# A change to a kernel

A Trainium2 kernel in raw Bass. Each change is traced through the code before it is run; then its result is given, and at the end why.

## The inputs

From the reference program:

~~~python
kernel_name = 'mk_conv_preact_d1_conv_nchw128_r2_c775bd'
_drawn_inputs = setup_inputs
def setup_inputs(seed: int=0):
    np.random.seed(seed)
    _w = jnp.asarray
    def _rec_inputs():
        import jax
        import jax.numpy as jnp
        _gk = jax.random.key(seed)
        x = -0.0002091 + 1 * jax.random.normal(jax.random.fold_in(_gk, 1), (32, 64, 56, 56), jnp.float32)
        return x
    x = _rec_inputs()
    def _L0_conv_setup():
        import jax, jax.numpy as jnp
        import numpy as np
        from jax import lax
        BN_EPS = 1e-05
        W_BITS = 8
        def quantize_weight(w, bits):
            qmax = 2.0 ** (bits - 1) - 1.0
            scale = jnp.max(jnp.abs(w)) / qmax
            wq = jnp.round(w / scale) * scale
            return w + lax.stop_gradient(wq - w)
        def conv3x3(x, w, b):
            y = lax.conv_general_dilated(x, w, window_strides=(1, 1), padding=((1, 1), (1, 1)), dimension_numbers=('NCHW', 'OIHW', 'NCHW'))
            return y + b[None, :, None, None]
        def batchnorm(x, gamma, beta):
            mu = jnp.mean(x, axis=(0, 2, 3), keepdims=True)
            var = jnp.var(x, axis=(0, 2, 3), keepdims=True)
            xhat = (x - mu) * lax.rsqrt(var + BN_EPS)
            return gamma[None, :, None, None] * xhat + beta[None, :, None, None]
        key = jax.random.key(seed)
        ks = jax.random.split(key, 5)
        N, C, H, W = (32, 64, 56, 56)
        x = jax.random.normal(ks[0], (N, C, H, W), dtype=jnp.float32)
        w1 = jax.random.normal(ks[1], (C, C, 3, 3), dtype=jnp.float32) * 0.05
        b1 = jax.random.normal(ks[2], (C,), dtype=jnp.float32) * 0.01
        w2 = jax.random.normal(ks[3], (C, C, 3, 3), dtype=jnp.float32) * 0.05
        b2 = jax.random.normal(ks[4], (C,), dtype=jnp.float32) * 0.01
        return {'x': x, 'w1': w1, 'b1': b1, 'gamma1': jnp.ones((C,), jnp.float32), 'beta1': jnp.zeros((C,), jnp.float32), 'w2': w2, 'b2': b2, 'gamma2': jnp.ones((C,), jnp.float32), 'beta2': jnp.zeros((C,), jnp.float32)}
    _L0_conv_all = _L0_conv_setup()
    _L0_conv_in = {k: v for k, v in _L0_conv_all.items() if k in ('w1', 'b1', 'gamma1', 'beta1', 'w2', 'b2', 'gamma2', 'beta2')}
    del _L0_conv_all
    return {'x': x, 'L0_conv_w1': _L0_conv_in['w1'], 'L0_conv_b1': _L0_conv_in['b1'], 'L0_conv_gamma1': _L0_conv_in['gamma1'], 'L0_conv_beta1': _L0_conv_in['beta1'], 'L0_conv_w2': _L0_conv_in['w2'], 'L0_conv_b2': _L0_conv_in['b2'], 'L0_conv_gamma2': _L0_conv_in['gamma2'], 'L0_conv_beta2': _L0_conv_in['beta2']}
def setup_inputs(seed=0):
    import zlib
    import numpy as np
    out = dict(_drawn_inputs(seed))
    spreads = {'L0_conv_gamma1': (1.0, 0.2),
     'L0_conv_beta1': (0.0, 0.1),
     'L0_conv_gamma2': (1.0, 0.2),
     'L0_conv_beta2': (0.0, 0.1)}
    factors = {}
    for name, (base, spread) in spreads.items():
        noise = np.random.default_rng([zlib.crc32(name.encode()), seed]).standard_normal(out[name].shape)
        drawn = base * np.exp(spread * noise) if base else spread * noise
        out[name] = jnp.asarray(drawn.astype(out[name].dtype))
    for name, factor in factors.items():
        out[name] = (out[name] * factor).astype(out[name].dtype)
    return out
~~~

## The kernel

This version passes the check below. Parts that the changes do not touch are left out, as marked.

~~~python
from contextlib import ExitStack
import concourse.bass as bass
from concourse import mybir
F32 = mybir.dt.float32
F16 = mybir.dt.float16
BF16 = mybir.dt.bfloat16
U32 = mybir.dt.uint32
ALU = mybir.AluOpType
ACT = mybir.ActivationFunctionType
AX = mybir.AxisListType
P = 128
BODY = 4
GN_EPS = 1e-5
BN_EPS = 1e-5
QMAX = 127.0
ROUND = 12582912.0
GN_SCALE = 512.0
BN_SCALE = 64.0
def conv_block_kernel(nc, x, w1, b1, g1, be1, w2, b2, g2, be2, out):
    NIMG, C, H, W = x.shape
    assert C == 64 and H % 2 == 0
    J = H // 2
    KB = J + 1
    PIX = J * W
    ROWS_PER_BANK = 7
    NCH = J // ROWS_PER_BANK
    CH = ROWS_PER_BANK * W
    NPAIR = NCH // 2
    HALF = 2 * ROWS_PER_BANK + 1
    DIRECT = (4, 1)
    assert NPAIR == 2 and J % (2 * ROWS_PER_BANK) == 0 and NIMG % BODY == 0 and CH <= 512
    RES = 20
    SPILL = NIMG - RES
    assert RES % BODY == 0 and SPILL % BODY == 0 and SPILL <= RES - 2 * BODY + BODY
    GRP = 2
    with ExitStack() as ctx:
        def sb(name, shape, dt):
            return ctx.enter_context(nc.sbuf_tensor(name, shape, dt))
        def psum(name, shape, dt):
            return ctx.enter_context(nc.psum_tensor(name, shape, dt))
        def sem(name):
            return ctx.enter_context(nc.semaphore(name))
        y1_spill = nc.dram_tensor("y1_spill", [SPILL, P, PIX], F32, kind="Internal").ap()
        y2_spill = nc.dram_tensor("y2_spill", [SPILL, C, H, W], F32, kind="Internal").ap()
        slots_sb = sb("slots_sb", [P, RES * J + 2, W], F32)
        xin = sb("xin", [P, 4 * J + 1, W], F32)
        act = sb("act", [P, 2, KB, W], F32)
# ... lines 48 to 54 left out
        assert cuts[-1] <= PIX
        part = lambda n: first_only[:, cuts[n]:cuts[n + 1]]
        wraw = part(0)
        wpad = part(1).bitcast(BF16)[0:C].rearrange("o (x y i) -> o x y i", x=3, y=5)
        wmat = [part(2).bitcast(BF16).rearrange("p (x r m) -> p x r m", x=3, r=2), sb("wmat2", [P, 3, 2, P], BF16)]
        same_channel = part(3)
        gn_avg = spare2[:, 0:P]
        ident = spare2[0:C, P:P + C // 2].bitcast(BF16)
        bn_avg = sb("bn_avg", [P, P], F32)
# ... lines 64 to 70 left out
        gn_tup = sb("gn_tup", [P, 2, 4, 6], F32)
        gn_mv = sb("gn_mv", [P, 2, 2], F32)
        gn_sq = sb("gn_sq", [P, 2], F32)
        gn_g = sb("gn_g", [P, 2, 2], F32)
        gn_var = sb("gn_var", [P, 2], F32)
        gn_sd = sb("gn_sd", [P, 2], F32)
        gn_tmp = sb("gn_tmp", [P, 4, 2], F32)
        gn_s_all = sb("gn_s_all", [P, NIMG], F32)
        gn_b_all = sb("gn_b_all", [P, NIMG], F32)
# ... lines 80 to 89 left out
        stat_ps = psum("stat_ps", [P, 512], F32)
# ... lines 91 to 106 left out
        gn_tuples = sem("gn_tuples")
        gn_step_a = sem("gn_step_a")
        gn_scale_ready = sem("gn_scale_ready")
        gn_moments = sem("gn_moments")
        gn_combined = sem("gn_combined")
        gn_step_b = sem("gn_step_b")
        gn_copied = sem("gn_copied")
        gn_var_ready = sem("gn_var_ready")
        gn_sd_ready = sem("gn_sd_ready")
        gn_coef_ready = sem("gn_coef_ready")
# ... lines 117 to 144 left out
        def odd_even(ap):
            return ap.rearrange("c (j h) w -> h c j w", h=2)
        def run_slots(eng, start, stop, body):
            n = (stop - start) // BODY
            if n >= 2 and (stop - start) % BODY == 0:
                with eng.Fori(0, n) as it:
                    for k in range(BODY):
                        body(it * BODY + (start + k), start + k)
            else:
                for i in range(start, stop):
                    body(i, i)
        def slot_row(slot, r):
            return slot * J + (1 if r >= SPILL else 0)
        def xin_rows(b, k0, k1):
            return slice(b * J + k0, b * J + k1)
        def image_of(q, r):
            return q if r < SPILL else q + SPILL if r < RES else q - RES + SPILL
# ... lines 162 to 168 left out
        EARLY = 7
        OWN = len(own_buffers)
        def first_use(b):
            return OWN + (b - OWN) % 4
        def x3_buffer(r):
            return own_buffers[r if r < OWN else r % 4]
        PADS_W, PADS_0, PADS_1 = 1, 4, 7
        MASKS = 4
# ... lines 177 to 179 left out
        def _(sp):
# ... lines 181 to 207 left out
            def pass1(i, r):
                if r + 5 < NIMG:
                    load_x(i + 5, r + 5)
                b = r % 2
                sp.wait_ge(pair_evac[0][1], i + 1)
                done = stage_stored[0][b]
                if r < SPILL:
                    for h in range(2):
                        sp.dma_start(y1_spill[i, C * h:C * h + C, :],
                                     stage[C * h:C * h + C, b].rearrange("p j w -> p (j w)")).then_inc(done, 16)
                else:
                    base = slot_row(i - SPILL, r - SPILL)
                    sp.dma_start(slots_sb[0:C, bass.ds(base + 1, J), :], stage[C:P, b]).then_inc(done, 16)
                    sp.dma_start(slots_sb[C:P, bass.ds(base, J), :], stage[0:C, b]).then_inc(done, 16)
            run_slots(sp, 0, BODY, pass1)
            run_slots(sp, BODY, SPILL, pass1)
# ... lines 224 to 228 left out
            def load_y1(p, r):
                b = r % 4
                base = slot_row(p - RES, r - RES)
                img = p - RES
                sp.dma_start(slots_sb[0:C, bass.ds(base + 1, J), :],
                             y1_spill[img, C:P, :].rearrange("p (j w) -> p j w", w=W)).then_inc(y1_loaded[b], 16)
                sp.dma_start(slots_sb[C:P, bass.ds(base, J), :],
                             y1_spill[img, 0:C, :].rearrange("p (j w) -> p j w", w=W)).then_inc(y1_loaded[b], 16)
            def load_x3(q, r, img):
                if r >= OWN + 4:
                    sp.wait_ge(out_ready, q - 3)
                elif r >= OWN:
                    sp.wait_ge(out_ready, r % 4 + 1)
                buf = x3_buffer(r).rearrange("p (j w) -> p j w", w=W)
                loaded = x3_own_loaded[r] if r < OWN else x3_loaded[r % 4]
                src = x[img].rearrange("c (h r) w -> h c r w", h=2)
                for h in range(2):
                    sp.dma_start(buf[C * h:C * h + C], src[h]).then_inc(loaded, 16)
# ... lines 247 to 291 left out
            def load_y2(m, r):
                sp.wait_ge(out_stored[r % 4], (m - r % 4) * 8 + 32)
                for h in range(2):
                    sp.dma_start(slots_sb[C * h:C * h + C, bass.ds(slot_row(m, r), J), :],
                                 y2_spill[m].rearrange("c (h r) w -> h c r w", h=2)[h]).then_inc(y2_loaded[r % 4], 16)
            def pass3(q, r):
# ... lines 298 to 300 left out
                for h in range(2):
                    sp.dma_start(dst[h], slots_sb[C * h:C * h + C, bass.ds(base, J), :]).then_inc(out_stored[r % 4], 16)
                if r < 4:
                    n = first_use(q)
# ... lines 305 to 315 left out
        def _(pool):
# ... lines 317 to 319 left out
            def cores_together():
                for semaphore, count in ((pads_zeroed, zeroed), (masks_made, made), (absmax_all, reduced)):
                    if count:
                        pool.wait_ge(semaphore, count)
            def zero(*paddings):
                nonlocal zeroed
                for padding in paddings:
                    cores_together()
                    nc.gpsimd.memset(padding, 0.0).then_inc(pads_zeroed, 1)
                    zeroed += 1
            def diagonal(m, pattern, base, fill):
                nonlocal made
                cores_together()
                nc.gpsimd.affine_select(out=m, in_=m, compare_op=ALU.not_equal, fill=fill, base=base,
                                        pattern=pattern, channel_multiplier=1).then_inc(masks_made, 1)
                made += 1
            def largest(n):
                nonlocal reduced
                cores_together()
                pool.wait_ge(absmax_ready, n + 1)
                nc.gpsimd.partition_all_reduce(wstat[:, n + 2:n + 3], wstat[:, n:n + 1], P,
                                               bass.bass_isa.ReduceOp.max).then_inc(absmax_all, 1)
                reduced += 1
            zero(wpad[:, :, 0:5:4, :])
# ... lines 344 to 355 left out
        def _(sc):
            def split_hi(ph, i, r):
                k = r % 2
                sc.wait_ge(act_ready[ph], i + 1)
                if r >= 2:
                    sc.wait_ge(pair_done[ph][1], i - 1)
                nc.scalar.copy(hi[:, k, :], act[:, k]).then_inc(hi_ready[ph], 1)
            def normalise(ph, i, r, rows, func, scale, bias):
                k = r % 2
                if r >= 2:
                    sc.wait_ge(lo_ready[ph], i - 1)
                nc.scalar.activation(act[:, k, 1:J, :], rows(0, P, 1, J), func, bias=bias(0, P), scale=scale(0, P))
                nc.scalar.activation(act[C:P, k, 0, :], rows(C, P, 0, 1), func, bias=bias(C, P), scale=scale(C, P))
                nc.scalar.activation(act[0:C, k, J, :], rows(0, C, J, KB), func, bias=bias(0, C),
                                     scale=scale(0, C)).then_inc(act_ready[ph], 1)
            def halves(ph, i, func, rows, scale, bias):
                k = i % 2
                if i >= 2:
                    sc.wait_ge(pair_done[ph][1], i - 1)
                nc.scalar.activation(hi[C:P, k, 0], rows(C, P, 0, 1), func, bias=bias(C, P), scale=scale(C, P))
                nc.scalar.activation(hi[:, k, 1:HALF], rows(0, P, 1, HALF), func, bias=bias(0, P),
                                     scale=scale(0, P)).then_inc(half_hi[ph], 1)
                if i >= 2:
                    sc.wait_ge(lo_ready[ph], i - 1)
                nc.scalar.activation(act[:, k, HALF:J, :], rows(0, P, HALF, J), func, bias=bias(0, P), scale=scale(0, P))
                nc.scalar.activation(act[0:C, k, J, :], rows(0, C, J, KB), func, bias=bias(0, C),
                                     scale=scale(0, C)).then_inc(act_ready[ph], 1)
                sc.wait_ge(act_ready[ph], i + 1)
                nc.scalar.copy(hi[:, k, HALF:KB], act[:, k, HALF:KB]).then_inc(hi_ready[ph], 1)
            def x_args(i, r):
                def rows(a, b, k0, k1):
                    ap = xin[a:b, xin_rows(r % 4, k0, k1), :]
                    return ap.rearrange("p k w -> p (k w)") if k1 - k0 == 1 else ap
                return rows, lambda a, b: gn_s_all[a:b, bass.ds(i, 1)], lambda a, b: gn_b_all[a:b, bass.ds(i, 1)]
            def halves_x(i):
                sc.wait_ge(gn_coef_ready, i + 1)
                rows, scale, bias = x_args(i, i)
                halves(0, i, ACT.Identity, rows, scale, bias)
            def normalise_x(i, r):
                sc.wait_ge(gn_coef_ready, i + 1)
                rows, scale, bias = x_args(i, r)
                normalise(0, i, r, rows, ACT.Identity, scale, bias)
            def halves_y1():
                sc.wait_ge(stage_stored[0][0], 16 * SPILL + 32)
                halves(1, 0, ACT.Relu, lambda a, b, k0, k1: slots_sb[a:b, k0:k1, :],
                       lambda a, b: A1[a:b, :], lambda a, b: B1[a:b, :])
            def normalise_y1(i, r):
                if r >= RES:
                    sc.wait_ge(y1_loaded[r % 4], i * 8 + (32 - 8 * (r % 4) - 8 * RES))
                else:
                    sc.wait_ge(stage_stored[0][r % 2], (i - r % 2) * 16 + (16 * SPILL + 32))
                base = slot_row(i if r < RES else i - RES, r % RES)
                normalise(1, i, r, lambda a, b, k0, k1: slots_sb[a:b, bass.ds(base + k0, k1 - k0), :],
                          ACT.Relu, lambda a, b: A1[a:b, :], lambda a, b: B1[a:b, :])
            def evacuate(ph, i, r, p):
                b = r % 2
                if p == 0 and r >= 2:
                    sc.wait_ge(stage_stored[ph][b], (i - b) * (16 if ph == 0 else 32))
                    sc.wait_ge(stage_read[ph], i - 1)
                if p == 0 and r < 2 and ph == 1:
                    sc.wait_ge(stage_stored[0][b], 16 * NIMG)
                sc.wait_ge(pair_done[ph][p], i + 1)
                rows = 2 * ROWS_PER_BANK
                nc.scalar.activation(
                    stage[:, b, p * rows:(p + 1) * rows, :].rearrange("q (n j) w -> q n (j w)", n=2),
                    conv_ps[:, 2 * p:2 * p + 2, 0:CH], ACT.Identity, bias=par[:, 3 * ph:3 * ph + 1],
                    scale=evac_scale[:, ph:ph + 1]).then_inc(pair_evac[ph][p], 1)
            def gn_sqrt(i, r):
                m = r % 2
                sc.wait_ge(gn_var_ready, i + 1)
                nc.scalar.activation(gn_sd[:, m:m + 1], gn_var[:, m:m + 1], ACT.Sqrt, scale=-1.0).then_inc(gn_sd_ready, 1)
            def pass1(i, r):
                evacuate(0, i - 1, r - 1, 1)
                if r + 1 < NIMG:
                    normalise_x(i + 1, r + 1)
                    split_hi(0, i + 1, r + 1)
                if r + 2 < NIMG:
                    gn_sqrt(i + 2, r + 2)
                if r < NIMG:
                    evacuate(0, i, r, 0)
            sc.wait_ge(pads_zeroed, PADS_W)
            nc.scalar.activation(warm[:, :], wpad[:, 0, 0, 0:1], ACT.Sqrt)
            sc.wait_ge(transposed, 1)
            nc.scalar.copy(wmat[0][:, :, :, :], wt_ps[0][:, :, :, :]).then_inc(wmat_ready, 1)
            gn_sqrt(0, 0)
            sc.wait_ge(pads_zeroed, PADS_0)
            halves_x(0)
            gn_sqrt(1, 1)
            sc.wait_ge(pads_zeroed, PADS_1)
            sc.wait_ge(params_loaded, 12 * 16)
            sc.wait_ge(evac_scale_ready, 1)
            evacuate(0, 0, 0, 0)
            halves_x(1)
            evacuate(0, 0, 0, 1)
            gn_sqrt(2, 2)
            halves_x(2)
            evacuate(0, 1, 1, 0)
            evacuate(0, 1, 1, 1)
            gn_sqrt(3, 3)
            halves_x(3)
            evacuate(0, 2, 2, 0)
            gn_sqrt(4, 4)
            run_slots(sc, 3, BODY, pass1)
            run_slots(sc, BODY, NIMG - BODY, pass1)
            run_slots(sc, NIMG - BODY, NIMG + 1, pass1)
            def bn_sqrt(ph):
                sc.wait_ge(bn_var_ready[ph], 1)
                nc.scalar.activation(bn_sd[:, ph:ph + 1], bn_w[:, ph, 3:4], ACT.Sqrt, scale=-1.0).then_inc(bn_sd_ready[ph], 1)
            bn_sqrt(0)
            sc.wait_ge(bn_coef_ready[0], 1)
            sc.wait_ge(evac_scale_ready, 2)
            def pass2(i, r):
                if r + 1 < NIMG and r >= 0:
                    split_hi(1, i + 1, r + 1)
                if r + 2 < NIMG:
                    normalise_y1(i + 2, r + 2)
                if r >= 0:
                    evacuate(1, i, r, 0)
                    evacuate(1, i, r, 1)
# ... lines 475 to 482 left out
            def pass3(q, r):
                if r >= RES:
                    sc.wait_ge(y2_loaded[r % 4], q * 8 + (32 - 8 * (r % 4) - 8 * RES))
                if r < SPILL:
                    sc.wait_ge(stage_stored[1][r % 2], (q - r % 2) * 32 + (32 * RES + 64))
                base = slot_row(q if r < RES else q - RES, r % RES)
                img = image_of(q, r)
                slot = slots_sb[:, bass.ds(base, J), :]
                nc.scalar.activation(slot, slot, ACT.Identity,
                                     bias=skip_b[:, bass.ds(img, 1)], scale=A2).then_inc(u_ready, 1)
            run_slots(sc, 0, SPILL, pass3)
            run_slots(sc, SPILL, RES, pass3)
            run_slots(sc, RES, NIMG, pass3)
        @block.vector
        def _(dve):
            steps = 0
            def setup_step(ins):
                nonlocal steps
                steps += 1
                ins.then_inc(wprep, 1)
                dve.wait_ge(wprep, steps)
            def weight_absmax(n):
                dve.wait_ge(weights_loaded[n], 32)
                nc.vector.tensor_reduce(wstat[:, n:n + 1], wraw[:, :], AX.X, ALU.max,
                                        apply_absolute_value=True).then_inc(absmax_ready, 1)
            def quantise(n):
                dve.wait_ge(absmax_all, n + 1)
# ... lines 510 to 514 left out
                nc.vector.tensor_scalar(
                    wpad[:, :, 1:4, :].rearrange("o kx ky i -> o i ky kx"),
                    wraw[0:C, :].rearrange("o (i ky kx) -> o i ky kx", ky=3, kx=3), ROUND, None,
                    ALU.subtract).then_inc(quantised, 1)
                nc.vector.tensor_scalar(evac_scale[:, n:n + 1], qscale[:, n:n + 1],
                                        1.0 / (GN_SCALE, BN_SCALE)[n], None, ALU.mult).then_inc(evac_scale_ready, 1)
            def power_of_two():
                dve.wait_ge(params_loaded, 12 * 16)
                setup_step(nc.vector.tensor_reduce(pabs[:, 0:1], par[:, 1:3], AX.X, ALU.add, apply_absolute_value=True))
                setup_step(nc.vector.tensor_scalar(pabs[:, 1:2].bitcast(U32), pabs[:, 0:1].bitcast(U32), 0x7F800000, None,
                                                   ALU.bitwise_and))
                setup_step(nc.vector.tensor_scalar(pow2[:, 0:1], pabs[:, 1:2], 2.0 ** -60, None, ALU.max))
                setup_step(nc.vector.reciprocal(pabs[:, 0:1], pow2[:, 0:1]))
                setup_step(nc.vector.tensor_scalar(pow2[:, 1:2], pabs[:, 0:1], BN_SCALE, None, ALU.mult))
                setup_step(nc.vector.tensor_scalar(bn_affine[:, 0, 0:1], par[:, 1:2], 0.5, pow2[:, 1:2], ALU.mult, ALU.mult))
                setup_step(nc.vector.tensor_scalar(bn_affine[:, 0, 1:2], par[:, 2:3], pow2[:, 1:2], None, ALU.mult))
                setup_step(nc.vector.tensor_scalar(bn_affine[:, 1, 0:1], par[:, 4:5], 0.5, None, ALU.mult))
                setup_step(nc.vector.tensor_copy(bn_affine[:, 1, 1:2], par[:, 5:6]))
            def averages():
                dve.wait_ge(masks_made, MASKS)
                pairs = same_channel[:, :].rearrange("p (g e) -> p g e", e=GRP)
                for e in range(GRP):
                    ins = nc.vector.tensor_tensor(gn_avg[:, :].rearrange("p (g e) -> p g e", e=GRP)[:, :, e],
                                                  pairs[:, :, 0], pairs[:, :, 1], ALU.add)
                ins.then_inc(averages_made, 1)
            def bn_average():
                nc.vector.tensor_scalar(bn_avg[:, :], same_channel[:, :], GRP * BODY / NIMG, None,
                                        ALU.mult).then_inc(averages_made, 1)
            def conv2_matrix():
                dve.wait_ge(transposed, 2)
                nc.vector.tensor_scalar(wmat[1][:, :, :, :], wt_ps[1][:, :, :, :], pow2[:, 0:1], None,
                                        ALU.mult).then_inc(wmat_ready, 1)
            def gn_stats(i, r, parts=(0, 1, 2, 3)):
                b, m = r % 4, r % 2
                if parts[0] == 0:
                    if r == 0:
                        dve.wait_ge(x0_first_rows, 32)
                    else:
                        dve.wait_ge(x_loaded[b], i * 8 + (32 - 8 * b))
                    if r >= 2:
                        dve.wait_ge(gn_moments, i - 1)
                for t in parts:
                    if r == 0 and t == 2:
                        dve.wait_ge(x_loaded[b], 32)
                    if t < 3:
                        nc.vector.bn_stats(gn_tup[:, m, t, :],
                                           xin[:, xin_rows(b, 1 + t * third, 1 + (t + 1) * third), :].rearrange("p k w -> p (k w)"))
                    else:
                        nc.vector.bn_stats(gn_tup[C:P, m, 3, :], xin[C:P, b * J, :])
                        nc.vector.bn_stats(gn_tup[0:C, m, 3, :], xin[0:C, b * J + J, :]).then_inc(gn_tuples, 1)
            def chain(semaphore, base):
                n = 0
                def step(ins):
                    nonlocal n
                    n += 1
                    ins.then_inc(semaphore, 1)
                    dve.wait_ge(semaphore, base + n)
                return step
            B1_STEPS, B_STEPS = 2, 5
            def gn_chain_a(i, r):
                m = r % 2
                mean, second = gn_mv[:, m, 0:1], gn_mv[:, m, 1:2]
                dve.wait_ge(gn_tuples, i + 1)
                if r >= 2:
                    dve.wait_ge(gn_combined, i - 1)
                nc.vector.memset(gn_sq[:, m:m + 1], 0.0)
                nc.vector.bn_aggr(gn_mv[:, m, :], gn_tup[:, m].rearrange("p a b -> p (a b)")).then_inc(gn_step_a, 1)
                dve.wait_ge(gn_step_a, i + 1)
                nc.vector.scalar_tensor_tensor(out=second, in0=mean, scalar=mean, in1=second,
                                               op0=ALU.mult, op1=ALU.add).then_inc(gn_moments, 1)
            def gn_chain_b1(i, r):
                m = r % 2
                mean = gn_g[:, m, 0:1]
                step = chain(gn_step_b, i * B_STEPS)
                dve.wait_ge(gn_combined, i + 1)
                step(nc.vector.tensor_copy(gn_g[:, m, :], stat_ps[:, 2 * m:2 * m + 2]))
                step(nc.vector.scalar_tensor_tensor(out=gn_tmp[:, 0, m:m + 1], in0=mean, scalar=mean,
                                                    in1=gn_g[:, m, 1:2], op0=ALU.mult, op1=ALU.subtract))
                nc.vector.tensor_scalar(gn_var[:, m:m + 1], gn_tmp[:, 0, m:m + 1], 0.0, GN_EPS, ALU.min,
                                        ALU.subtract).then_inc(gn_var_ready, 1)
            def gn_chain_b2(i, r):
                m = r % 2
                root, correction, scale = gn_tmp[:, 2, m:m + 1], gn_tmp[:, 1, m:m + 1], gn_s_all[:, bass.ds(i, 1)]
                step = chain(gn_step_b, i * B_STEPS + B1_STEPS)
                dve.wait_ge(gn_sd_ready, i + 1)
                step(nc.vector.reciprocal(root, gn_sd[:, m:m + 1]))
                step(nc.vector.scalar_tensor_tensor(out=correction, in0=root, scalar=root, in1=gn_var[:, m:m + 1],
                                                    op0=ALU.mult, op1=ALU.mult))
                step(nc.vector.tensor_scalar(gn_tmp[:, 3, m:m + 1], correction, 0.5 * GN_SCALE, 1.5 * GN_SCALE,
                                             ALU.mult, ALU.add))
                nc.vector.tensor_tensor(scale, gn_tmp[:, 3, m:m + 1], root, ALU.mult).then_inc(gn_scale_ready, 1)
                dve.wait_ge(gn_scale_ready, i + 1)
                nc.vector.scalar_tensor_tensor(out=gn_b_all[:, bass.ds(i, 1)], in0=gn_g[:, m, 0:1], scalar=-1.0, in1=scale,
                                               op0=ALU.mult, op1=ALU.mult).then_inc(gn_coef_ready, 1)
            def half_act_x(i):
                k = i % 2
                dve.wait_ge(gn_coef_ready, i + 1)
                for a, b, k0, k1 in ((C, P, 0, 1), (0, P, 1, HALF)):
                    ins = nc.vector.tensor_scalar(act[a:b, k, k0:k1, :], xin[a:b, xin_rows(i % 4, k0, k1), :],
                                                  gn_s_all[a:b, i:i + 1], gn_b_all[a:b, i:i + 1], ALU.mult, ALU.add)
                ins.then_inc(half_act[0], 1)
            def half_lo_x(i):
                k = i % 2
                dve.wait_ge(half_act[0], i + 1)
                dve.wait_ge(half_hi[0], i + 1)
                nc.vector.tensor_tensor(lo[:, k, 0:HALF], act[:, k, 0:HALF], hi[:, k, 0:HALF],
                                        ALU.subtract).then_inc(half_lo[0], 1)
            def half_lo_y1():
                for a, b, k0, k1 in ((C, P, 0, 1), (0, P, 1, HALF)):
                    ins = nc.vector.tensor_scalar(act[a:b, 0, k0:k1, :], slots_sb[a:b, k0:k1, :], A1[a:b, :], B1[a:b, :],
                                                  ALU.mult, ALU.add)
                ins.then_inc(half_act[1], 1)
                dve.wait_ge(half_act[1], 1)
                dve.wait_ge(half_hi[1], 1)
                nc.vector.scalar_tensor_tensor(out=lo[:, 0, 0:HALF], in0=act[:, 0, 0:HALF], scalar=0.0,
                                               in1=hi[:, 0, 0:HALF], op0=ALU.max,
                                               op1=ALU.subtract).then_inc(half_lo[1], 1)
            def rest_lo(ph, i):
                dve.wait_ge(hi_ready[ph], i + 1)
                nc.vector.tensor_tensor(lo[:, i % 2, HALF:KB], act[:, i % 2, HALF:KB], hi[:, i % 2, HALF:KB],
                                        ALU.subtract).then_inc(lo_ready[ph], 1)
            def split_lo(ph, i, r):
                k = r % 2
                dve.wait_ge(hi_ready[ph], i + 1)
                nc.vector.tensor_tensor(lo[:, k, :], act[:, k], hi[:, k, :], ALU.subtract).then_inc(lo_ready[ph], 1)
            def bn_stats(ph, i, r, p, chunks=(0, 1)):
                dve.wait_ge(pair_evac[ph][p], i + 1)
                if r % BODY == 0 and p == 0 and r >= BODY:
                    dve.wait_ge(bn_sums[ph], i)
                rows = ROWS_PER_BANK
                for n in chunks:
                    c = 2 * p + n
                    ins = nc.vector.bn_stats(bn_tup[:, (r % BODY) * NCH + c, :],
                                             stage[:, r % 2, c * rows:(c + 1) * rows, :].rearrange("q j w -> q (j w)"))
                if c == NCH - 1:
                    ins.then_inc(stage_read[ph], 1)
            def bn_accumulate(ph, i, r):
                base = i - (BODY - 1)
                mean, second = bn_mv[:, 0:1], bn_mv[:, 1:2]
                dve.wait_ge(stage_read[ph], i + 1)
                nc.vector.memset(bn_sq[:, :], 0.0)
                nc.vector.bn_aggr(bn_mv[:, :], bn_tup[:, :, :].rearrange("p a b -> p (a b)")).then_inc(bn_step[ph], BODY // 2)
                dve.wait_ge(bn_step[ph], base + BODY // 2)
                nc.vector.scalar_tensor_tensor(out=second, in0=mean, scalar=mean, in1=second, op0=ALU.mult,
                                               op1=ALU.add).then_inc(bn_step[ph], BODY // 2)
                dve.wait_ge(bn_step[ph], base + BODY)
                nc.vector.tensor_tensor(bn_acc[ph][:, :], bn_acc[ph][:, :], bn_mv[:, :], ALU.add).then_inc(bn_sums[ph], BODY)
            def bn_coefficients(ph):
                step = chain(bn_chain[ph], 0)
# ... lines 664 to 666 left out
                dve.wait_ge(bn_combined[ph], 1)
                step(nc.vector.tensor_copy(bn_w[:, ph, 0:2], stat_ps[:, 0:2]))
                step(nc.vector.scalar_tensor_tensor(out=v(2), in0=mean, scalar=mean, in1=v(1), op0=ALU.mult, op1=ALU.subtract))
                nc.vector.tensor_scalar(neg_var, v(2), 0.0, BN_EPS, ALU.min, ALU.subtract).then_inc(bn_var_ready[ph], 1)
                step(nc.vector.tensor_scalar(neg_mean, mean, -1.0, None, ALU.mult))
                dve.wait_ge(bn_sd_ready[ph], 1)
                step(nc.vector.reciprocal(root, bn_sd[:, ph:ph + 1]))
                nc.vector.tensor_tensor(v(7), root, half_gamma, ALU.mult)
                step(nc.vector.scalar_tensor_tensor(out=v(6), in0=root, scalar=root, in1=neg_var, op0=ALU.mult, op1=ALU.mult))
                step(nc.vector.scalar_tensor_tensor(out=v(8), in0=v(6), scalar=3.0, in1=v(7), op0=ALU.add, op1=ALU.mult))
                shift = nc.vector.scalar_tensor_tensor(out=v(9), in0=v(8), scalar=neg_mean, in1=beta, op0=ALU.mult, op1=ALU.add)
                if ph == 0:
                    shift.then_inc(bn_coef_ready[0], 1)
                else:
                    step(shift)
                    nc.vector.tensor_scalar(skip_b[:, :], gn_b_all[:, :], v(9), None, ALU.add).then_inc(skip_coef, 1)
            def skip_coefficients():
                nc.vector.tensor_scalar(skip_s[:, :], gn_s_all[:, :], 1.0 / GN_SCALE, None, ALU.mult).then_inc(skip_coef, 1)
                nc.vector.tensor_scalar(gn_b_all[:, :], gn_b_all[:, :], 1.0 / GN_SCALE, None, ALU.mult).then_inc(skip_coef, 1)
                dve.wait_ge(skip_coef, 2)
            def lo_and_last_bn(ph, i, r):
                if r >= 1:
                    bn_stats(ph, i - 1, r - 1, 1)
                if 0 <= r + 1 < NIMG:
                    split_lo(ph, i + 1, r + 1)
                if r >= 1 and r % BODY == 0:
                    bn_accumulate(ph, i - 1, r - 1)
            def pass1(i, r):
                ahead = r + 2 < NIMG
                if ahead:
                    gn_stats(i + 2, r + 2)
                    gn_chain_a(i + 2, r + 2)
                bn_stats(0, i - 1, r - 1, 1, chunks=(0,))
                if ahead:
                    gn_chain_b1(i + 2, r + 2)
                bn_stats(0, i - 1, r - 1, 1, chunks=(1,))
                if ahead:
                    gn_chain_b2(i + 2, r + 2)
                if r + 1 < NIMG:
                    split_lo(0, i + 1, r + 1)
                if r % BODY == 0:
                    bn_accumulate(0, i - 1, r - 1)
                if r < NIMG:
                    bn_stats(0, i, r, 0)
            weight_absmax(0)
            for n in range(2):
                setup_step(nc.vector.memset(bn_acc[n][:, :], 0.0))
            quantise(0)
            averages()
            gn_stats(0, 0)
            gn_chain_a(0, 0)
            gn_chain_b1(0, 0)
            gn_chain_b2(0, 0)
            dve.wait_ge(pads_zeroed, PADS_1)
            for i in range(4):
                half_act_x(i)
                gn_stats(i + 1, i + 1, parts=(0,))
                if i >= 2:
                    bn_stats(0, i - 2, i - 2, 1)
                half_lo_x(i)
                gn_stats(i + 1, i + 1, parts=(1, 2, 3))
                gn_chain_a(i + 1, i + 1)
                rest_lo(0, i)
                gn_chain_b1(i + 1, i + 1)
                if i >= 1:
                    bn_stats(0, i - 1, i - 1, 0)
                gn_chain_b2(i + 1, i + 1)
            run_slots(dve, 3, BODY, pass1)
            run_slots(dve, BODY, NIMG - BODY, pass1)
            bn_average()
            weight_absmax(1)
            power_of_two()
            run_slots(dve, NIMG - BODY, NIMG - BODY + 1, pass1)
            quantise(1)
            run_slots(dve, NIMG - BODY + 1, NIMG - 1, pass1)
            conv2_matrix()
            run_slots(dve, NIMG - 1, NIMG + 1, pass1)
            bn_coefficients(0)
            def pass2(i, r):
                lo_and_last_bn(1, i, r)
                if 0 <= r < NIMG:
                    bn_stats(1, i, r, 0)
            dve.wait_ge(bn_coef_ready[0], 1)
            half_lo_y1()
# ... lines 751 to 756 left out
            def pass3(q, r):
                img = image_of(q, r)
                xs = x3_buffer(r)
                if r < OWN:
                    dve.wait_ge(x3_own_loaded[r], 32)
                else:
                    dve.wait_ge(x3_loaded[r % 4], (q - first_use(r % 4)) * 8 + 32)
                u = slots_sb[:, bass.ds(slot_row(q if r < RES else q - RES, r % RES), J), :].rearrange("p j w -> p (j w)")
                dve.wait_ge(u_ready, q + 1)
                nc.vector.scalar_tensor_tensor(out=u, in0=xs, scalar=skip_s[:, bass.ds(img, 1)], in1=u,
                                               op0=ALU.mult, op1=ALU.add).then_inc(sum_ready, 1)
                dve.wait_ge(sum_ready, q + 1)
                nc.vector.scalar_tensor_tensor(out=u, in0=u, scalar=0.0, in1=xs,
                                               op0=ALU.max, op1=ALU.add).then_inc(out_ready, 1)
            for q in range(RES - BODY):
                pass3(q, q)
            run_slots(dve, RES - BODY, RES, pass3)
            run_slots(dve, RES, NIMG, pass3)
        @block.tensor
        def _(pe):
            pe.wait_ge(masks_made, 1)
            def weight_transposes(n):
                pe.wait_ge(quantised, n + 1)
                for kx in range(3):
                    for pair, o, ky in ((0, 0, 1), (0, 1, 0), (1, 0, 3), (1, 1, 2)):
                        mm = nc.tensor.transpose(wt_ps[n][:, kx, pair, o * C:(o + 1) * C],
                                                 wpad[:, kx, ky:ky + 2, :].rearrange("o a i -> o (a i)"), ident[:, :])
                mm.then_inc(transposed, 1)
            weight_transposes(0)
            def gn_combine(i, r):
                m = r % 2
                pe.wait_ge(gn_moments, i + 1)
                if r >= 2:
                    pe.wait_ge(gn_var_ready, i - 1)
                nc.tensor.matmul(stat_ps[:, 2 * m:2 * m + 2], gn_avg[:, :], gn_mv[:, m, :],
                                 start=True, stop=True).then_inc(gn_combined, 1)
            TAPS = ((1, 0), (0, 0), (0, 1), (2, 0), (2, 1), (1, 1))
            conv_rows = conv_ps[:, :, 0:CH].rearrange("p c (r w) -> p c r w", w=W)
            def conv(ph, i, r, combine=()):
                k = r % 2
                halves = r < DIRECT[ph]
                for p in range(NPAIR):
                    if halves and p == 0:
                        pe.wait_ge(half_lo[ph], i + 1)
                    elif halves or p == 0:
                        pe.wait_ge(hi_ready[ph], i + 1)
                        pe.wait_ge(lo_ready[ph], i + 1)
                    if r >= 1:
                        pe.wait_ge(pair_evac[ph][p], i)
                    for n, (kx, pair) in enumerate(TAPS):
                        w0, w1 = max(0, 1 - kx), min(W, W + 1 - kx)
                        for part in (hi, lo):
                            for c in range(2 * p, 2 * p + 2):
                                k0 = c * ROWS_PER_BANK + pair
                                mm = nc.tensor.matmul(conv_rows[:, c, :, w0:w1], wmat[ph][:, kx, pair, :],
                                                      part[:, k, k0:k0 + ROWS_PER_BANK, w0 + kx - 1:w1 + kx - 1],
                                                      start=n == 0 and part is hi, stop=n == 5 and part is lo)
                        if n == 5:
                            mm.then_inc(pair_done[ph][p], 1)
                        for at, ahead in combine:
                            if (p, n) == at:
                                gn_combine(i + ahead, r + ahead)
            def pass1(i, r):
                conv(0, i, r, combine=(((0, 5), 2),) if r + 2 < NIMG else ())
            def keep_warm(n, count):
                for _ in range(count):
                    nc.tensor.matmul(conv_ps[:, 0, 0:CH], wmat[n][:, 0, 0, :],
                                     wmat[n][:, :, :, :].rearrange("p a b m -> p (a b m)")[:, 0:CH], start=True, stop=True)
            pe.wait_ge(averages_made, 1)
            pe.wait_ge(wmat_ready, 1)
            keep_warm(0, WARM0)
            gn_combine(0, 0)
            keep_warm(0, WARM1)
            conv(0, 0, 0, combine=(((0, 3), 1),))
            conv(0, 1, 1, combine=(((0, 1), 1),))
            conv(0, 2, 2, combine=(((0, 1), 1),))
            conv(0, 3, 3, combine=(((0, 1), 1), ((1, 5), 2)))
            run_slots(pe, BODY, NIMG - BODY, pass1)
            run_slots(pe, NIMG - BODY, NIMG - 2, pass1)
            weight_transposes(1)
            run_slots(pe, NIMG - 2, NIMG, pass1)
            pe.wait_ge(pair_evac[0][1], NIMG)
            pe.wait_ge(wmat_ready, 2)
            keep_warm(1, WARM2)
            def bn_combine(ph):
                pe.wait_ge(averages_made, 2)
                pe.wait_ge(bn_sums[ph], NIMG)
                nc.tensor.matmul(stat_ps[:, 0:2], bn_avg[:, :], bn_acc[ph][:, :], start=True, stop=True).then_inc(bn_combined[ph], 1)
            bn_combine(0)
            keep_warm(1, WARM3)
            run_slots(pe, 0, BODY, lambda i, r: conv(1, i, r))
            run_slots(pe, BODY, NIMG, lambda i, r: conv(1, i, r))
            bn_combine(1)
_INS = ['x', 'L0_conv_w1', 'L0_conv_b1', 'L0_conv_gamma1', 'L0_conv_beta1',
        'L0_conv_w2', 'L0_conv_b2', 'L0_conv_gamma2', 'L0_conv_beta2']
def kernel(**inputs):
# ... lines 853 to 858 left out
    for name in _INS:
        a = _np.ascontiguousarray(inputs[name])
        arrays[f"in_{name}_dram"] = a
        args.append(nc.dram_tensor(f"in_{name}_dram", a.shape, _mybir.dt.from_np(a.dtype), kind="ExternalInput").ap())
    shape = inputs["x"].shape
    args.append(nc.dram_tensor("out_0_dram", shape, _mybir.dt.float32, kind="ExternalOutput").ap())
# ... lines 865 to 868 left out
~~~

## The check

Each version is built for the chip and then run in the instruction-level simulator with its race detector on. The run must end, and the outputs must be finite and agree with the reference within bounds. A version can fail by a data race, a semaphore race, a deadlock, NaN or inf, wrong values, a read of memory that it has not written, or a refusal by the build. The simulator fills memory that was never written with NaN and refuses most reads of bytes that still belong to an earlier tile.

## Change 1, to the kernel above

~~~diff
--- before.py
+++ after.py
@@ -32,6 +32,7 @@
     RES = 20
     SPILL = NIMG - RES
     assert RES % BODY == 0 and SPILL % BODY == 0 and SPILL <= RES - 2 * BODY + BODY
+    ALONE = 4
     GRP = 2
     with ExitStack() as ctx:
         def sb(name, shape, dt):
@@ -392,7 +393,7 @@
                 rows, scale, bias = x_args(i, i)
                 halves(0, i, ACT.Identity, rows, scale, bias)
             def normalise_x(i, r):
-                sc.wait_ge(gn_coef_ready, i + 1)
+                sc.wait_ge(gn_coef_ready, i + 2 - r % 2)
                 rows, scale, bias = x_args(i, r)
                 normalise(0, i, r, rows, ACT.Identity, scale, bias)
             def halves_y1():
@@ -424,13 +425,16 @@
                 m = r % 2
                 sc.wait_ge(gn_var_ready, i + 1)
                 nc.scalar.activation(gn_sd[:, m:m + 1], gn_var[:, m:m + 1], ACT.Sqrt, scale=-1.0).then_inc(gn_sd_ready, 1)
+            def gn_pair_sqrt(i):
+                sc.wait_ge(gn_var_ready, i + 2)
+                nc.scalar.activation(gn_sd[:, :], gn_var[:, :], ACT.Sqrt).then_inc(gn_sd_ready, 2)
             def pass1(i, r):
                 evacuate(0, i - 1, r - 1, 1)
                 if r + 1 < NIMG:
                     normalise_x(i + 1, r + 1)
+                    if r % 2 == 0 and r + 2 < NIMG:
+                        gn_pair_sqrt(i + 2)
                     split_hi(0, i + 1, r + 1)
-                if r + 2 < NIMG:
-                    gn_sqrt(i + 2, r + 2)
                 if r < NIMG:
                     evacuate(0, i, r, 0)
             sc.wait_ge(pads_zeroed, PADS_W)
@@ -454,7 +458,7 @@
             gn_sqrt(3, 3)
             halves_x(3)
             evacuate(0, 2, 2, 0)
-            gn_sqrt(4, 4)
+            gn_pair_sqrt(4)
             run_slots(sc, 3, BODY, pass1)
             run_slots(sc, BODY, NIMG - BODY, pass1)
             run_slots(sc, NIMG - BODY, NIMG + 1, pass1)
@@ -564,10 +568,10 @@
                         nc.vector.bn_stats(gn_tup[0:C, m, 3, :], xin[0:C, b * J + J, :]).then_inc(gn_tuples, 1)
             def chain(semaphore, base):
                 n = 0
-                def step(ins):
+                def step(ins, count=1):
                     nonlocal n
-                    n += 1
-                    ins.then_inc(semaphore, 1)
+                    n += count
+                    ins.then_inc(semaphore, count)
                     dve.wait_ge(semaphore, base + n)
                 return step
             B1_STEPS, B_STEPS = 2, 5
@@ -606,6 +610,40 @@
                 dve.wait_ge(gn_scale_ready, i + 1)
                 nc.vector.scalar_tensor_tensor(out=gn_b_all[:, bass.ds(i, 1)], in0=gn_g[:, m, 0:1], scalar=-1.0, in1=scale,
                                                op0=ALU.mult, op1=ALU.mult).then_inc(gn_coef_ready, 1)
+            def gn_pair_a(i, r):
+                dve.wait_ge(gn_tuples, i + 2)
+                dve.wait_ge(gn_combined, i)
+                nc.vector.memset(gn_sq[:, :], 0.0)
+                for m in range(2):
+                    ins = nc.vector.bn_aggr(gn_mv[:, m, :], gn_tup[:, m].rearrange("p a b -> p (a b)"))
+                ins.then_inc(gn_step_a, 1)
+                dve.wait_ge(gn_step_a, i + 1)
+                nc.vector.tensor_tensor(gn_sq[:, :], gn_mv[:, :, 0], gn_mv[:, :, 0], ALU.mult).then_inc(gn_step_a, 1)
+                dve.wait_ge(gn_step_a, i + 2)
+                nc.vector.tensor_tensor(gn_mv[:, :, 1], gn_mv[:, :, 1], gn_sq[:, :], ALU.add).then_inc(gn_moments, 2)
+            PAIR_STEPS = 8
+            def pair_base(i):
+                return i * (PAIR_STEPS // 2) + ALONE * (B_STEPS - PAIR_STEPS // 2)
+            def gn_pair_b1(i, r):
+                step = chain(gn_step_b, pair_base(i))
+                dve.wait_ge(gn_combined, i + 2)
+                step(nc.vector.tensor_copy(gn_g[:, :, :].rearrange("p a b -> p (a b)"), stat_ps[:, 0:4]))
+                step(nc.vector.tensor_tensor(gn_tmp[:, 0, :], gn_g[:, :, 0], gn_g[:, :, 0], ALU.mult))
+                step(nc.vector.tensor_tensor(gn_tmp[:, 1, :], gn_g[:, :, 1], gn_tmp[:, 0, :], ALU.subtract))
+                nc.vector.tensor_scalar(gn_var[:, :], gn_tmp[:, 1, :], 0.0, GN_EPS, ALU.max, ALU.add).then_inc(gn_var_ready, 2)
+            def gn_pair_b2(i, r):
+                scale = gn_s_all[:, bass.ds(i, 2)]
+                step = chain(gn_step_b, pair_base(i) + 3)
+                dve.wait_ge(gn_sd_ready, i + 2)
+                step(nc.vector.reciprocal(gn_tmp[:, 2, :], gn_sd[:, :]))
+                step(nc.vector.tensor_tensor(gn_tmp[:, 0, :], gn_tmp[:, 2, :], gn_tmp[:, 2, :], ALU.mult))
+                step(nc.vector.tensor_tensor(gn_tmp[:, 1, :], gn_tmp[:, 0, :], gn_var[:, :], ALU.mult))
+                step(nc.vector.tensor_scalar(gn_tmp[:, 3, :], gn_tmp[:, 1, :], -0.5 * GN_SCALE, 1.5 * GN_SCALE,
+                                             ALU.mult, ALU.add), count=2)
+                nc.vector.tensor_tensor(scale, gn_tmp[:, 3, :], gn_tmp[:, 2, :], ALU.mult).then_inc(gn_scale_ready, 2)
+                dve.wait_ge(gn_scale_ready, i + 2)
+                nc.vector.scalar_tensor_tensor(out=gn_b_all[:, bass.ds(i, 2)], in0=gn_g[:, :, 0], scalar=-1.0, in1=scale,
+                                               op0=ALU.mult, op1=ALU.mult).then_inc(gn_coef_ready, 2)
             def half_act_x(i):
                 k = i % 2
                 dve.wait_ge(gn_coef_ready, i + 1)
@@ -692,16 +730,16 @@
                 if r >= 1 and r % BODY == 0:
                     bn_accumulate(ph, i - 1, r - 1)
             def pass1(i, r):
-                ahead = r + 2 < NIMG
-                if ahead:
-                    gn_stats(i + 2, r + 2)
-                    gn_chain_a(i + 2, r + 2)
-                bn_stats(0, i - 1, r - 1, 1, chunks=(0,))
-                if ahead:
-                    gn_chain_b1(i + 2, r + 2)
-                bn_stats(0, i - 1, r - 1, 1, chunks=(1,))
-                if ahead:
-                    gn_chain_b2(i + 2, r + 2)
+                if r % 2 == 0 and r + 3 < NIMG:
+                    gn_stats(i + 3, r + 3)
+                    gn_pair_a(i + 2, r + 2)
+                    bn_stats(0, i - 1, r - 1, 1)
+                    gn_pair_b1(i + 2, r + 2)
+                    gn_pair_b2(i + 2, r + 2)
+                else:
+                    bn_stats(0, i - 1, r - 1, 1)
+                    if r + 3 < NIMG:
+                        gn_stats(i + 3, r + 3)
                 if r + 1 < NIMG:
                     split_lo(0, i + 1, r + 1)
                 if r % BODY == 0:
@@ -718,19 +756,24 @@
             gn_chain_b1(0, 0)
             gn_chain_b2(0, 0)
             dve.wait_ge(pads_zeroed, PADS_1)
-            for i in range(4):
+            def start(i, chain_a, chain_b1, chain_b2):
                 half_act_x(i)
                 gn_stats(i + 1, i + 1, parts=(0,))
                 if i >= 2:
                     bn_stats(0, i - 2, i - 2, 1)
                 half_lo_x(i)
                 gn_stats(i + 1, i + 1, parts=(1, 2, 3))
-                gn_chain_a(i + 1, i + 1)
+                if i == ALONE - 1:
+                    gn_stats(i + 2, i + 2)
+                chain_a(i + 1, i + 1)
                 rest_lo(0, i)
-                gn_chain_b1(i + 1, i + 1)
+                chain_b1(i + 1, i + 1)
                 if i >= 1:
                     bn_stats(0, i - 1, i - 1, 0)
-                gn_chain_b2(i + 1, i + 1)
+                chain_b2(i + 1, i + 1)
+            for i in range(ALONE - 1):
+                start(i, gn_chain_a, gn_chain_b1, gn_chain_b2)
+            start(ALONE - 1, gn_pair_a, gn_pair_b1, gn_pair_b2)
             run_slots(dve, 3, BODY, pass1)
             run_slots(dve, BODY, NIMG - BODY, pass1)
             bn_average()
@@ -790,9 +833,14 @@
                     pe.wait_ge(gn_var_ready, i - 1)
                 nc.tensor.matmul(stat_ps[:, 2 * m:2 * m + 2], gn_avg[:, :], gn_mv[:, m, :],
                                  start=True, stop=True).then_inc(gn_combined, 1)
+            def gn_combine_pair(i, r):
+                pe.wait_ge(gn_moments, i + 2)
+                pe.wait_ge(gn_var_ready, i)
+                nc.tensor.matmul(stat_ps[:, 0:4], gn_avg[:, :], gn_mv[:, :, :].rearrange("p a b -> p (a b)"),
+                                 start=True, stop=True).then_inc(gn_combined, 2)
             TAPS = ((1, 0), (0, 0), (0, 1), (2, 0), (2, 1), (1, 1))
             conv_rows = conv_ps[:, :, 0:CH].rearrange("p c (r w) -> p c r w", w=W)
-            def conv(ph, i, r, combine=()):
+            def conv(ph, i, r, combine=None, at=None):
                 k = r % 2
                 halves = r < DIRECT[ph]
                 for p in range(NPAIR):
@@ -813,11 +861,13 @@
                                                       start=n == 0 and part is hi, stop=n == 5 and part is lo)
                         if n == 5:
                             mm.then_inc(pair_done[ph][p], 1)
-                        for at, ahead in combine:
-                            if (p, n) == at:
-                                gn_combine(i + ahead, r + ahead)
+                        if combine and (p, n) == at:
+                            combine()
             def pass1(i, r):
-                conv(0, i, r, combine=(((0, 5), 2),) if r + 2 < NIMG else ())
+                if r % 2 == 0 and r + 2 < NIMG:
+                    conv(0, i, r, lambda: gn_combine_pair(i + 2, r + 2), at=(0, 3))
+                else:
+                    conv(0, i, r)
             def keep_warm(n, count):
                 for _ in range(count):
                     nc.tensor.matmul(conv_ps[:, 0, 0:CH], wmat[n][:, 0, 0, :],
@@ -827,10 +877,10 @@
             keep_warm(0, WARM0)
             gn_combine(0, 0)
             keep_warm(0, WARM1)
-            conv(0, 0, 0, combine=(((0, 3), 1),))
-            conv(0, 1, 1, combine=(((0, 1), 1),))
-            conv(0, 2, 2, combine=(((0, 1), 1),))
-            conv(0, 3, 3, combine=(((0, 1), 1), ((1, 5), 2)))
+            conv(0, 0, 0, lambda: gn_combine(1, 1), at=(0, 3))
+            conv(0, 1, 1, lambda: gn_combine(2, 2), at=(0, 1))
+            conv(0, 2, 2, lambda: gn_combine(3, 3), at=(0, 1))
+            conv(0, 3, 3, lambda: gn_combine_pair(4, 4), at=(0, 2))
             run_slots(pe, BODY, NIMG - BODY, pass1)
             run_slots(pe, NIMG - BODY, NIMG - 2, pass1)
             weight_transposes(1)
~~~

### Trace

1. The hunks in order.
 - `ALONE = 4` is a new constant.
 - `normalise_x` now waits `gn_coef_ready >= i + 2 - r % 2`.
 - `gn_pair_sqrt` writes both columns of `gn_sd`, increments by 2, and replaces `gn_sqrt` for images 4 and up. It sits before `split_hi`.
 - `chain.step` gains `count`.
 - `gn_pair_a`, `gn_pair_b1` and `gn_pair_b2` handle two images over `gn_sq`, `gn_mv`, `gn_g`, `gn_tmp`, `gn_var`, `gn_s_all` and `gn_b_all`.
 - DVE `pass1` runs the pair work at even r and takes statistics three images ahead. The prologue becomes `start`, whose trip 3 is paired.
 - `gn_combine_pair` writes `stat_ps[:, 0:4]`. `conv` takes a callable and one place.

2. Do the small semaphores keep their counts across the switch from single to pair?
 - `gn_step_a`: images 0 to 3 leave 4. Pair 4 raises it to 5 and waits `i + 1 = 5`, then raises it to 6 and waits 6. Pair 6 gives 7 and 8; pair 30 gives 31 and 32.
 - `gn_step_b`: four singles of 2 + 3 steps leave 20. `pair_base(4) = 4*4 + 4*(5-4) = 20`. b1 makes three steps (23). b2 starts at base + 3 and adds 1, 1, 1 and `count=2`, reaching 28. `pair_base(6) = 24 + 4 = 28`, and pair 30 starts at 124.
 - `gn_moments`, `gn_combined`, `gn_var_ready`, `gn_sd_ready`, `gn_scale_ready` and `gn_coef_ready` each stand at 4 after the singles and rise by 2 per pair, matching the `i + 2` waits. Increments above 1 already exist in `bn_step` and `bn_sums`, on the same kind of semaphore.

3. Are all images' statistics taken exactly once? `start(0..3)` takes 1 to 4, and trip 3 adds 5 through `gn_stats(i + 2, i + 2)`. `pass1(3)` is odd and takes 6. `pass1(4)` takes 7 and then runs pair 6, whose wait `gn_tuples >= 8` is met by images 0 to 7. `pass1(27)` takes 30; `pass1(28)` has 28 + 3 = 31 < 32, takes 31 and runs pair 30. `pass1(29)` and later take none. ACT's guard `r % 2 == 0 and r + 2 < NIMG` and PE's equal guard also end at 28. The three engines agree.

4. Can `gn_stats` overwrite tuples that `bn_aggr` still reads? It waits `gn_moments >= i - 1`.
 - Image 5 in `start(3)`: wait 4, reached when image 3's second moment was made; column 1 was last aggregated for image 3.
 - Image 6: wait 5, which only pair 4's jump from 4 to 6 meets, and that pair read column 0.
 - Image 7: wait 6, same pair, column 1. Image 8 in `pass1(5)`: wait 7, met by pair 6's jump to 8. Each closes on the right aggregation.

5. Do the x buffers bear the longer look-ahead? Image i + 3 shares its buffer with i - 1. SP issues `load_x(i + 3)` in its `pass1(i - 2)`, behind `pair_evac[0][1] >= i - 2` from the trip before. At DVE `pass1(i)`, the previous trip already ended on `bn_stats(0, i - 1, ..., 0)`, which implies conv(i - 1) had its activations, so image i - 1 was normalised. For image 5 in `start(3)`, SP's first trip issues it before any evacuation wait, and image 1's readers have finished. `load_x` itself is left out. The overwrite by image i + 4 comes after image i's coefficients, and those follow its statistics in either form.

6. Is there a deadlock at the first pair?
 - DVE `start(3)`: `gn_pair_a(4)` waits `gn_combined >= 4`, already met by b1(3) in `start(2)`. It then raises `gn_moments` to 6.
 - PE conv(3) at place (0, 2) needs `half_lo >= 4`, done earlier in the same DVE trip, `pair_evac[0][0] >= 3`, then moments 6 and `gn_var_ready >= 4`.
 - That evacuation, `evacuate(0, 2, 2, 0)`, follows `halves_x(3)` and needs `stage_read >= 1`, given by `bn_stats(0, 0, 0, 1)` in `start(2)`.
 - `rest_lo(0, 3)` needs `hi_ready >= 4`, from `halves_x(3)`. ACT then waits var 6 and answers with sd 6. No wait points backwards.

7. The steady even trip, i = 8.
 - DVE: stats 11; pair_a(10) waits combined 10, given in conv(6); moments become 12. `bn_stats(7, p=1)` needs ACT's evacuation of 7, which needs only conv(7).
 - b1 needs combined 12: conv(8) at (0, 3), which needs lo of 8 (previous DVE trip) and `pair_evac[0][0] >= 8`, from ACT `pass1(7)`.
 - b2 needs sd 12: ACT `pass1(8)` evacuates 7, normalises 9 with coefficient count 10 (already there), with `lo_ready >= 8` already made, then takes the root. The root, placed before `split_hi`, needs nothing later from DVE.
 - `split_lo(9)` follows `split_hi(9)`, whose `pair_done[0][1] >= 8` needs conv(7).
 - Odd ACT trip 9: `normalise_x(10)` waits 12, produced in DVE trip 8. At ACT trip 3 `normalise_x(4)` waits 6, produced by `start(3)`.

8. Are the shared small tensors ordered?
 - `gn_mv` is rewritten after `gn_combined >= i`, so every earlier matmul has read it. PE reads it after `gn_moments >= i + 2`.
 - `stat_ps[:, 0:4]` is overwritten after `gn_var_ready >= i`, which follows the earlier copy. DVE reads it after `gn_combined`, so no bank collision. The open conv group lies in `conv_ps`, while `stat_ps` is a full bank of its own, so `start=True` clears nothing else; the Trainium skill describes that clear as one bank wide on the written quadrants.
 - `gn_sd` is rewritten after `gn_var_ready` for the new pair, which DVE issues behind the earlier reciprocal and its step wait. `gn_var` is rewritten after the earlier `gn_sd_ready` wait.

9. Same-engine hazards on DVE matter, since the Trainium skill warns that the DRAIN after every DVE op does not make a same-engine read after write safe. `gn_sq` is squared after the `gn_step_a` wait covering both `bn_aggr`s; the add waits again. In b1 and b2 each dependent operation follows a `step` wait, and `gn_b_all` waits `gn_scale_ready` before reading `scale`. The unwaited `gn_coef_ready` and `gn_var_ready` writes are next read behind other waits: `gn_var` after `gn_sd_ready`.

10. Does the sign change hold? The old variance was negative with `scale=-1.0`. The new one is `max(second - mean^2, 0) + eps`, the root has default scale, and the correction uses `-0.5`. So scale = 512 * root * (1.5 - 0.5 * root^2 * var), as before. Images 0 to 3 keep the old sign throughout, and no pair reads their variance.

11. Shapes: `gn_mv` as [P, 4] gives mean and second per image, landing in columns 2m and 2m + 1, copied to `gn_g` in the same order. `bass.ds(i, 2)` ends at columns 30 and 31. The new operands are F32, with at most one PSUM input. `conv(1, ...)` passes no callable. `bn_combine(0)` reuses columns 0 and 1 only after `bn_sums` reaches 32, past the last pair's copy.

12. No fault was found. The riskiest new access is the four-column matmul into `stat_ps` from `gn_mv`, closed by `pe.wait_ge(gn_moments, i + 2)` and `pe.wait_ge(gn_var_ready, i)`. The remaining doubt is in the unseen waits of `load_x`. The forecast is that the version should pass.

Verdict before the run: it passes the check (chance of passing: 88 in 100).

### Result

The version passed the check.

## Why change 1 passed

A near version failed with a data race:

~~~text
RaceCondition: Single-core race (core 0)
READ(gn_g) without proper synchronization with prior op WRITE(gn_g) which is DVE instruction #114, but this READ is only synchronized with DVE instructions through #112.
Prior Instruction I-2723 : DVE TensorCopy wait:S[gn_combined]>=6 out=[dt.float32@gn_g_set:[[4, 128], [1, 4]]] in=[dt.float32@stat_ps_set:[[512, 128], [1, 4]]]  update:S[gn_step_b]++1
Current Instruction I-2725 : DVE TensorTensor wait:S[gn_step_b]>=17 out=[dt.float32@gn_tmp_set:[[8, 128], [1, 2]]] in=[dt.float32@gn_g_set:[[4, 128], [2, 2]], dt.float32@gn_g_set:[[4, 128], [2, 2]]] op=AluOpType.mult  update:S[gn_step_b]++1
~~~

From that version to this one:

~~~diff
--- before.py
+++ after.py
@@ -624,5 +624,5 @@
             PAIR_STEPS = 8
             def pair_base(i):
-                return i * (PAIR_STEPS // 2) + ALONE * (B_STEPS - 1 - PAIR_STEPS // 2)
+                return i * (PAIR_STEPS // 2) + ALONE * (B_STEPS - PAIR_STEPS // 2)
             def gn_pair_b1(i, r):
                 step = chain(gn_step_b, pair_base(i))
~~~

The easiest place to break is the handover of `gn_step_b` from single images to pairs. `chain` waits for absolute values, so its base must equal every increment already made.

Each single image makes `B_STEPS = 5` increments: two in `gn_chain_b1` and three in `gn_chain_b2`. Images 0 to 3 therefore leave 20. The passing `pair_base(4)` is 4*4 + 4*(5 - 4) = 20, so the wait after the `gn_g` copy is 21, which only that copy can satisfy. A pair adds 3 + 1 + 1 + 1 + 2 = 8, giving 28, which is `pair_base(6)`.

The near version subtracted one more: 4*4 + 4*(5 - 1 - 4) = 16. Its wait after the copy is 17, while the semaphore already stands at 20. The message shows exactly this. The TensorCopy waits `S[gn_combined]>=6`, which is pair 4, and the TensorTensor that reads `gn_g` waits only `S[gn_step_b]>=17`. Every pair base is four too low there, so those waits lag behind.

The rule is in the message, which demands synchronization between two DVE instructions. The Trainium skill agrees: the drain between Vector instructions does not make a same-engine read after write safe.

On a chip. No chip run of this version is shown, and a pass in the simulator leaves that open.

The trace in hindsight. The forecast was right. Step 2 decided it: it counted 20 increments before the first pair and matched them to `pair_base(4)`, then 28 to `pair_base(6)`. Step 9 supplied the need for those waits.

Step 9 has one false phrase: "`gn_sq` is squared after the `gn_step_a` wait". The code squares the means `gn_mv[:, :, 0]` and writes the product to `gn_sq`. The ordering it claims holds.

The remaining counts hold when recomputed. Step 5 rested in part on the unprinted `load_x`; the pass settles that doubt for the simulator only. Step 12 named the four-column matmul as riskiest, while the near run broke at the step base; step 2 had covered that place.

To carry over. When a chain of absolute semaphore waits changes its number of steps per image partway, add up every increment made before the switch and compare it with the new base: a base that is too low lets dependent Vector instructions through without waiting.
